# CIN recommendation tower: embedding gathers, three interaction layers, MLP head

A Trainium2 kernel in raw Bass, and a series of changes to it. Each change is traced through the code, then its result is given.

The batch is processed in 16 steps of 64 rows, with five queues coupled only by semaphores. The pool queue gathers embedding rows and multiplies three or four of the 16 tiles in layers 1 and 2; the scalar queue rounds the rows to a high part, copies shifted banks out of PSUM and applies ReLU; the vector queue forms the low part, most products and the sums. The sync queue stores each step's rows to `x0_rows` and `x0_parts` in DRAM and loads them back as broadcasts into `x0bc`, two steps ahead for the store and one for the broadcast. The tensor queue contracts products from the four-slot ring `prod` into `y0_ps`, `y1_ps` and `y2_ps`, and interleaves the shift matmuls of a later step. A final MLP runs in the tail on the pooled sums `z`, and `products`/`products_used`, `shifted`/`shift_copied`, the DMA counts and further semaphores order the queues.

## The inputs

The reference program's inputs, by name, type and shape:

~~~text
dense_ctx: float32 [1024, 16]
ids: int32 [1024, 32]
tbl_0: float32 [12500, 16]
tbl_1: float32 [1250, 16]
tbl_2: float32 [12500, 16]
tbl_3: float32 [125000, 16]
tbl_4: float32 [12500, 16]
tbl_5: float32 [1250, 16]
tbl_6: float32 [1250, 16]
tbl_7: float32 [1000, 16]
tbl_8: float32 [1000, 16]
tbl_9: float32 [1250, 16]
tbl_10: float32 [12500, 16]
tbl_11: float32 [12500, 16]
tbl_12: float32 [125000, 16]
tbl_13: float32 [125000, 16]
tbl_14: float32 [1250, 16]
tbl_15: float32 [12500, 16]
tbl_16: float32 [12500, 16]
tbl_17: float32 [125000, 16]
tbl_18: float32 [1250, 16]
tbl_19: float32 [1000, 16]
tbl_20: float32 [1000, 16]
tbl_21: float32 [125000, 16]
tbl_22: float32 [125000, 16]
tbl_23: float32 [125000, 16]
tbl_24: float32 [125000, 16]
tbl_25: float32 [1000, 16]
tbl_26: float32 [12500, 16]
tbl_27: float32 [125000, 16]
tbl_28: float32 [12500, 16]
tbl_29: float32 [1250, 16]
tbl_30: float32 [125000, 16]
tbl_31: float32 [1000, 16]
W_top1: float32 [208, 512]
b_top1: float32 [512]
W_top2: float32 [512, 256]
b_top2: float32 [256]
W_top3: float32 [256, 1]
L0_rec_W0: float32 [32, 32, 64]
L0_rec_W1: float32 [32, 64, 64]
L0_rec_W2: float32 [32, 64, 64]
~~~

## The kernel

This version passes the check below.

~~~python
from contextlib import ExitStack
import concourse.bass as bass
from concourse import mybir
F32 = mybir.dt.float32
F32R = mybir.dt.float32r
I32 = mybir.dt.int32
ALU = mybir.AluOpType
ACT = mybir.ActivationFunctionType
AX_X = mybir.AxisListType.X
P = 128
BATCH = 1024
FIELDS = 32
DIM = 16
MAPS = 64
DENSE = 16
HID1, HID2 = 512, 256
ROWS = [12500, 1250, 12500, 125000, 12500, 1250, 1250, 1000, 1000, 1250, 12500, 12500, 125000, 125000, 1250,
        12500, 12500, 125000, 1250, 1000, 1000, 125000, 125000, 125000, 125000, 1000, 12500, 125000, 12500,
        1250, 125000, 1000]
COLS = BATCH * DIM
HALF = 512
PAIR = 2 * HALF
STEPS = COLS // PAIR
STEP_B = BATCH // STEPS
HALF_B = STEP_B // 2
QUART = P // FIELDS
GATHERS = STEP_B // QUART
GROUP = 2
TILES = FIELDS * MAPS // P
POOL_TILES = 3
POOL_RANGES = {1: [13, 14, 15], 2: [13, 14, 15, 12]}
POOL_STEP = len(POOL_RANGES[1]) + len(POOL_RANGES[2])
GROUP_TILES = {1: [range(0, 2), range(2, 4), range(4, 6), range(6, 8), range(8, 10), range(10, 12), range(12, 13)],
               2: [range(0, 2), range(2, 4), range(4, 6), range(6, 8), range(8, 10), range(10, 11), range(11, 12)]}
GROUPS = len(GROUP_TILES[1])
LOADS = GROUP_TILES[1]
TWICE = 4
TWICE_GROUPS = TWICE // GROUP
SHIFT_TILES = 4
SHIFT_GROUPS = SHIFT_TILES // GROUP
SHIFT_RANGES = [range(GROUP * g, GROUP * (g + 1)) for g in range(SHIFT_GROUPS)]
LATE = 4
LOW_BEFORE = 5
LATE_LOW_BEFORE = 3
SHIFT_AT = [0, 1, 2, 3, 8, 9, 10, 11]
FIRST_SHIFT_AT = [range(5, 13), range(2, 10)]
SHIFTS_EARLY = 4
X0_BEFORE = 2
POOL_BEFORE = 2
EARLY_GATHERS = 11
FIRST_GATHERS = [(16, 0), (20, 6), (12, 7), (12, 7)]
FIRST_ROWS = len(FIRST_GATHERS) + 3
FIRST_BANKS = 4
BANKS = 2 * SHIFT_TILES
RING = 4
PER_STEP = 2 * GROUPS + SHIFT_GROUPS
X0_LOADS = 16 * QUART
MLP = ([(1, 0, j) for j in range(HID1 // P)] + [(2, 0, j) for j in range(HID2 // P)] +
       [(1, 1, j) for j in range(HID1 // P)] + [(3, 0, 0)] + [(2, 1, j) for j in range(HID2 // P)] + [(3, 1, 0)])
MLP_EARLY = HID1 // P
MLP_BANKS = 4
def first(s):
    return isinstance(s, int) and s == 0
def late(s):
    return isinstance(s, int) and s < LATE
def cin_tower_kernel(nc, table, ids, id_offset, dense_t, w0_a, w0_b, w0_sq, w1, w2, shifts,
                     wt1_a, wt1_b, bt1, wt2, bt2, wt3, x0_rows, x0_parts, out):
    with ExitStack() as ctx:
        def sb(name, shape, dt=F32):
            return ctx.enter_context(nc.sbuf_tensor(name, shape, dt))
        def bank(name):
            return ctx.enter_context(nc.psum_tensor(name, [P, HALF], F32))
        def sem(name):
            return ctx.enter_context(nc.semaphore(name))
        ids_sb = sb("ids_sb", [P, BATCH // QUART], I32)
        off_sb = sb("off_sb", [P, GATHERS], I32)
        row_first = sb("row_first", [P, FIRST_ROWS, GATHERS], I32)
        row_sb = sb("row_sb", [P, 2, GATHERS], I32)
        emb = sb("emb", [P, 2, GATHERS * DIM])
        emb_hi = sb("emb_hi", [P, 2, GATHERS * DIM], F32R)
        emb_lo = sb("emb_lo", [P, 2, GATHERS * DIM], F32R)
        shifts_sb = sb("shifts_sb", [2 * FIELDS, SHIFT_TILES, P], F32R)
        x0hl = sb("x0hl", [2 * FIELDS, PAIR], F32R)
        w0s_sb = sb("w0s_sb", [P, SHIFT_TILES, MAPS])
        wsq_sb = sb("wsq_sb", [P, MAPS])
        w1_sb = sb("w1_sb", [P, TILES, MAPS])
        w2_sb = sb("w2_sb", [P, TILES, MAPS])
        x0x4 = sb("x0x4", [P, PAIR])
        x0sh = sb("x0sh", [P, SHIFT_TILES, PAIR])
        x0bc = sb("x0bc", [P, TILES + TWICE + POOL_TILES, PAIR])
        prod = sb("prod", [P, RING, GROUP, PAIR])
        squares = sb("squares", [P, PAIR])
        pool_prod = sb("pool_prod", [P, len(POOL_RANGES[2]), PAIR])
        shifts_in = pool_prod[0:2 * FIELDS, 0, 0:SHIFT_TILES * P].rearrange("p (t c) -> p t c", c=P)
        w0a_sb = pool_prod[:, 1, 0:SHIFT_TILES * MAPS].rearrange("p (t k) -> p t k", k=MAPS)
        w0b_sb = pool_prod[:, 1, SHIFT_TILES * MAPS:2 * SHIFT_TILES * MAPS].rearrange("p (t k) -> p t k", k=MAPS)
        wsq_in = pool_prod[:, 2, 0:MAPS]
        x1_sb = sb("x1_sb", [P, 2, HALF])
        x2_sb = sb("x2_sb", [P, 2, HALF])
        relu = sb("relu", [P, 3, HALF])
        z = sb("z", [P, 3, STEPS * HALF_B])
        zt_a = x0bc[:, 3, :]
        zt_b = x0bc[0:MAPS + DENSE, 0, :]
        wt1a_sb = x0bc[:, 1, 0:HID1]
        wt1b_sb = x0bc[0:MAPS + DENSE, 1, HID1:2 * HID1]
        wt2_sb = x0bc[:, 2, :].rearrange("p (k n) -> p k n", n=HID2)
        wt3_sb = sb("wt3_sb", [P, HID2 // P])
        bt1_sb = sb("bt1_sb", [P, HID1 // P])
        bt2_sb = sb("bt2_sb", [P, HID2 // P])
        h1 = x0bc[:, 13:15, :].rearrange("p a (b n) -> p (a b) n", b=2)
        h2 = x0bc[:, 15:16, :].rearrange("p a (b n) -> p (a b) n", b=2)
        y_sb = x0bc[96:97, 0, :]
        y0_ps, y1_ps, y2_ps = bank("y0_ps"), bank("y1_ps"), bank("y2_ps")
        shift_ps = bank("shift_ps")
        x1_ps = ctx.enter_context(nc.psum_tensor("x1_ps", [P, 2, HALF], F32))
        x2_ps = ctx.enter_context(nc.psum_tensor("x2_ps", [P, 2, HALF], F32))
        mlp_ps = [y0_ps[:], shift_ps[:], x1_ps[:, 0, :], x1_ps[:, 1, :]]
        ids_in = sem("ids_in")
        weights_in = sem("weights_in")
        mlp_in = sem("mlp_in")
        gathered = [sem(f"gathered{i}") for i in range(2)]
        scratch_out = [sem(f"scratch_out{i}") for i in range(2)]
        x0_in = sem("x0_in")
        x0hl_in = sem("x0hl_in")
        high_done = sem("high_done")
        low_done = sem("low_done")
        shifted = sem("shifted")
        shift_copied = sem("shift_copied")
        bc_in = [sem(f"bc_in{g}") for g in range(GROUPS)]
        bc_pool_in = sem("bc_pool_in")
        rows_done = sem("rows_done")
        w0_ready = sem("w0_ready")
        products = sem("products")
        products_used = sem("products_used")
        pool_products = sem("pool_products")
        pool_products_used = sem("pool_products_used")
        x0_placed = sem("x0_placed")
        squared = sem("squared")
        squares_used = sem("squares_used")
        relu_done = [sem(f"relu{l}_done") for l in range(3)]
        spread_done = [sem(f"spread{l}_done") for l in range(2)]
        copied = [sem(f"copied{l}") for l in range(2)]
        summed = [sem(f"summed{l}") for l in range(3)]
        zt_ready = sem("zt_ready")
        mlp_mm = sem("mlp_mm")
        mlp_act = sem("mlp_act")
        stored = sem("stored")
        def layer0_end(s):
            return SHIFT_GROUPS if first(s) else s * PER_STEP - (GROUPS - SHIFT_GROUPS)
        def layer1_end(s):
            return PER_STEP * s + SHIFT_GROUPS + GROUPS
        def layer2_end(s, last=False):
            return PER_STEP * s + SHIFT_GROUPS + PER_STEP - (SHIFT_GROUPS if last else 0)
        def pool_end(s, l):
            return POOL_STEP * s + (POOL_STEP if l == 2 else len(POOL_RANGES[1]))
        def place(turn, t):
            if turn == 1 and t < TWICE:
                return TILES + t
            if turn == 1 and t >= TILES - POOL_TILES:
                return t + TWICE + POOL_TILES
            return t
        assert PER_STEP % RING == 0
        def slot0(s):
            return 0 if first(s) else (SHIFT_GROUPS + GROUPS) % RING
        SLOT1 = SHIFT_GROUPS % RING
        def slot2(last=False):
            return (SHIFT_GROUPS + GROUPS + (0 if last else SHIFT_GROUPS)) % RING
        def shift_bank(s, k):
            return [shift_ps[:], y1_ps[:], y2_ps[:], x2_ps[:, 0, :]][k % FIRST_BANKS] if first(s) else shift_ps[:]
        block = ctx.enter_context(nc.Block())
        def cols(s):
            return bass.ds(s * PAIR, PAIR)
        @block.sync
        def _(sp):
            sp.dma_start(ids_sb[:], ids).then_inc(ids_in, 16)
            sp.dma_start(off_sb[:], id_offset).then_inc(ids_in, 16)
            for dst, src in ((w0a_sb, w0_a), (w0b_sb, w0_b), (wsq_in, w0_sq), (w1_sb[:], w1), (w2_sb[:], w2),
                             (shifts_in, shifts)):
                sp.dma_start(dst, src).then_inc(weights_in, 16)
            def store_scratch(s, turn):
                sp.wait_ge(low_done, s + 1)
                for rows, part in ((x0_rows[:, cols(s)], emb[:]), (x0_parts[0:FIELDS, cols(s)], emb_hi[:]),
                                   (x0_parts[FIELDS:2 * FIELDS, cols(s)], emb_lo[:])):
                    sp.dma_start(rows.rearrange("f (q c) -> f q c", q=QUART),
                                 part.bitcast(F32)[:, turn, :]).then_inc(scratch_out[turn], 16)
            def load_parts(s, turn, n):
                if not first(s):
                    sp.wait_ge(shifted, s * BANKS)
                sp.wait_ge(scratch_out[turn], n * 48)
                sp.dma_start(x0hl[:].bitcast(F32), x0_parts[:, cols(s)]).then_inc(x0hl_in, 16)
            def load_x0(s):
                for g in range(QUART):
                    sp.dma_start(x0x4[FIELDS * g:FIELDS * (g + 1), :], x0_rows[:, cols(s)]).then_inc(x0_in, 16)
            def load_broadcast(s, turn, tiles, arrived):
                view = x0_rows[:, cols(s)].rearrange("(t h) c -> h t c", h=2)
                a, b = tiles[0], tiles[-1] + 1
                to = place(turn, a)
                for h in range(2):
                    sp.dma_start(x0bc[MAPS * h:MAPS * (h + 1), to:to + b - a, :],
                                 view[h, a:b].unsqueeze(0).to_broadcast([MAPS, b - a, PAIR])).then_inc(arrived, 16)
            def step(s, turn, n=None):
                if not first(s):
                    sp.wait_ge(products, layer2_end(s - 1))
                for g in range(TWICE_GROUPS):
                    load_broadcast(s + 1, 1 - turn, LOADS[g], bc_in[g])
                if not first(s):
                    sp.wait_ge(pool_products, pool_end(s - 1, 2))
                load_broadcast(s + 1, 1 - turn, range(TILES - POOL_TILES, TILES), bc_pool_in)
                if n is not None:
                    store_scratch(s + 2, turn)
                    if not late(s):
                        load_parts(s + 2, turn, n)
                for g in range(TWICE_GROUPS, GROUPS):
                    if g == X0_BEFORE + late(s) and n is not None:
                        sp.wait_ge(products_used, layer0_end(s + 1))
                        load_x0(s + 2)
                    if g < GROUPS - 1:
                        after = max(k for k in range(GROUPS) if set(GROUP_TILES[2][k]) & set(LOADS[g]))
                        sp.wait_ge(products, layer2_end(s) - GROUPS + after + 1)
                    else:
                        sp.wait_ge(pool_products, pool_end(s, 2))
                    load_broadcast(s + 1, 1 - turn, LOADS[g], bc_in[g])
                    if late(s) and g == X0_BEFORE:
                        load_parts(s + 2, turn, n)
            store_scratch(0, 0)
            load_parts(0, 0, 1)
            load_x0(0)
            for g in range(GROUPS):
                if g == 3:
                    sp.wait_ge(gathered[1], 16 * GATHERS)
                load_broadcast(0, 0, LOADS[g], bc_in[g])
                if g == 0:
                    load_broadcast(0, 0, range(TILES - POOL_TILES, TILES), bc_pool_in)
                if g == 3:
                    store_scratch(1, 1)
                if g == 4:
                    load_parts(1, 1, 1)
            sp.wait_ge(products_used, layer0_end(0))
            load_x0(1)
            for s in range(LATE):
                step(s, s % 2, s // 2 + 2)
            with sp.Fori(LATE // 2, STEPS // 2 - 1) as i:
                step(i * 2, 0, i + 2)
                step(i * 2 + 1, 1, i + 2)
            step(STEPS - 2, 0)
            sp.wait_ge(products, layer2_end(STEPS - 2))
            for dst, src in ((wt1a_sb, wt1_a), (wt1b_sb, wt1_b), (wt2_sb, wt2), (wt3_sb[:], wt3),
                             (bt1_sb[:], bt1), (bt2_sb[:], bt2), (zt_b[MAPS:, :], dense_t)):
                sp.dma_start(dst, src).then_inc(mlp_in, 16)
            sp.wait_ge(mlp_act, len(MLP))
            sp.dma_start(out.rearrange("b o -> o b"), y_sb).then_inc(stored, 16)
            sp.wait_ge(stored, 16)
        @block.gpsimd
        def _(pool):
            pool.wait_ge(ids_in, 32)
            def rows(s, turn, n):
                pool.wait_ge(scratch_out[turn], n * 48)
                pool.tensor_tensor(row_sb[:, turn, :], ids_sb[:, bass.ds(s * GATHERS, GATHERS)], off_sb[:],
                                   ALU.add).then_inc(rows_done, 1)
            def gather(turn, row, part):
                for n in range(GATHERS)[part]:
                    pool.indirect_dma_start(emb[:, turn, DIM * n:DIM * (n + 1)], None, table,
                                            bass.IndirectOffsetOnAxis(row[:, n:n + 1], 0)
                                            ).then_inc(gathered[turn], 16)
            def layer(s, turn, l, x, rows_of=None):
                if rows_of is not None:
                    pool.wait_ge(rows_done, rows_of - FIRST_ROWS + 1)
                pool.wait_ge(copied[l - 1], 4 * (s + 1))
                if l == 1:
                    pool.wait_ge(bc_pool_in, 32 * (s + 1))
                before = 0 if first(s) and l == 1 else pool_end(s, 1) if l == 2 else pool_end(s - 1, 2)
                for k, t in enumerate(POOL_RANGES[l]):
                    if k < len(POOL_RANGES[3 - l]) and not first(before):
                        pool.wait_ge(pool_products_used, before - len(POOL_RANGES[3 - l]) + k + 1)
                    pool.tensor_tensor(pool_prod[:, k], x0bc[:, place(turn, t), :],
                                       x[:].rearrange("p h c -> p (h c)"), ALU.mult).then_inc(pool_products, 1)
            def first_gathers(a, b):
                for k in range(a, b):
                    s, n = divmod(k, GATHERS)
                    if s >= 2 and n == 0:
                        pool.wait_ge(scratch_out[s % 2], s // 2 * 48)
                    gather(s % 2, row_first[:, s], slice(n, n + 1))
            def step(s, turn, n):
                row = row_sb[:, 1 - turn]
                rows(s + 3, 1 - turn, n)
                layer(s, turn, 1, x1_sb, s + 3)
                gather(1 - turn, row, slice(0, EARLY_GATHERS))
                layer(s, turn, 2, x2_sb)
                gather(1 - turn, row, slice(EARLY_GATHERS, None))
            pool.tensor_tensor(row_first[:], ids_sb[:, 0:FIRST_ROWS * GATHERS].rearrange("p (s n) -> p s n", n=GATHERS),
                               off_sb[:].unsqueeze(1).to_broadcast([P, FIRST_ROWS, GATHERS]), ALU.add)
            pool.drain()
            done = 2 * GATHERS
            first_gathers(0, done)
            pool.wait_ge(w0_ready, 4)
            for s, counts in enumerate(FIRST_GATHERS):
                for l, x in ((1, x1_sb), (2, x2_sb)):
                    layer(s, s % 2, l, x)
                    first_gathers(done, done + counts[l - 1])
                    done += counts[l - 1]
            assert done == (len(FIRST_GATHERS) + 3) * GATHERS
            with pool.Fori(len(FIRST_GATHERS) // 2, STEPS // 2 - 2) as i:
                step(i * 2, 0, i + 1)
                step(i * 2 + 1, 1, i + 2)
            step(STEPS - 4, 0, STEPS // 2 - 1)
            for s in range(STEPS - 3, STEPS):
                layer(s, s % 2, 1, x1_sb)
                layer(s, s % 2, 2, x2_sb)
        @block.vector
        def _(dve):
            dve.wait_ge(weights_in, 16 * 6)
            dve.tensor_tensor(w0s_sb[:], w0a_sb, w0b_sb, ALU.add).then_inc(w0_ready, 1)
            dve.tensor_scalar(wsq_sb[:], wsq_in, 1.0 / QUART, None, ALU.mult).then_inc(w0_ready, 1)
            dve.wait_ge(w0_ready, 1)
            own = slice(P - FIELDS, P)
            dve.tensor_copy(w0s_sb[own, SHIFT_TILES - 1, :], w0a_sb[own, SHIFT_TILES - 1, :]).then_inc(w0_ready, 1)
            def product(end, slot, count, left, right, fresh=False):
                if not fresh:
                    dve.wait_ge(products_used, end - RING)
                right = right[:].rearrange("p h c -> p (h c)").unsqueeze(1).to_broadcast([P, count, PAIR])
                dve.tensor_tensor(prod[:, slot, 0:count, :], left, right, ALU.mult).then_inc(products, 1)
            def low(s, turn, n):
                dve.wait_ge(high_done, s + 1)
                if not (isinstance(n, int) and n == 1):
                    dve.wait_ge(scratch_out[turn], (n - 1) * 48)
                dve.tensor_tensor(emb_lo[:, turn, :], emb[:, turn, :], emb_hi[:, turn, :].bitcast(F32),
                                  ALU.subtract).then_inc(low_done, 1)
            def layer0(s):
                dve.wait_ge(x0_placed, s + 1)
                for g in range(SHIFT_GROUPS):
                    dve.wait_ge(shift_copied, BANKS * s + 2 * GROUP * (g + 1))
                    end = layer0_end(s) - SHIFT_GROUPS + g + 1
                    product(end, (slot0(s) + g) % RING, GROUP, x0sh[:, GROUP * g:GROUP * (g + 1), :], x1_ps, first(s))
            def layer(s, turn, l, x, slot, end, low_of=None, low_before=LOW_BEFORE):
                dve.wait_ge(spread_done[l - 1], 4 * (s + 1))
                for g in range(GROUPS):
                    if low_of is not None and g == low_before:
                        low(*low_of)
                    if l == 1:
                        dve.wait_ge(bc_in[g], 32 * (s + 1))
                    at, count = place(turn, GROUP_TILES[l][g][0]), len(GROUP_TILES[l][g])
                    product(end - GROUPS + g + 1, (slot + g) % RING, count, x0bc[:, at:at + count, :], x,
                            first(s) and l == 1 and SHIFT_GROUPS + g < RING)
                if low_of is not None and low_before == GROUPS:
                    low(*low_of)
            def sums(s, l):
                dve.wait_ge(relu_done[l], s + 1)
                dve.tensor_reduce(z[:, l, bass.ds(s * HALF_B, HALF_B)],
                                  relu[:, l, :].rearrange("p (b d) -> p b d", d=DIM), AX_X,
                                  ALU.add).then_inc(summed[l], 1)
            def mlp_input(c):
                steps = STEPS // 2
                for l in range(3):
                    dve.wait_ge(summed[l], steps * (c + 1))
                for l, dst in enumerate((zt_a[0:MAPS, :], zt_a[MAPS:P, :], zt_b[0:MAPS, :])):
                    dst = dst[:, HALF * c:HALF * (c + 1)].rearrange("p (s h b) -> p s h b", h=2, b=HALF_B)
                    for h in range(2):
                        src = z[MAPS * h:MAPS * (h + 1), l, steps * HALF_B * c:steps * HALF_B * (c + 1)]
                        dve.tensor_copy(dst[:, :, h, :],
                                        src.rearrange("p (s b) -> p s b", b=HALF_B)).then_inc(zt_ready, 1)
            def step(s, turn, n=None, last=False):
                low_of = None if n is None else (s + 2, turn, n)
                if first(s):
                    layer(0, 0, 1, x1_ps, SLOT1, layer1_end(0), (1, 1, 1), 1)
                else:
                    layer(s, turn, 1, x1_ps, SLOT1, layer1_end(s), None if late(s) else low_of,
                          GROUPS if isinstance(s, int) and s == LATE else LOW_BEFORE)
                sums(s, 0)
                if not first(s):
                    sums(s - 1, 2)
                if last:
                    mlp_input(0)
                else:
                    layer0(s + 1)
                layer(s, turn, 2, x2_ps, slot2(last), layer2_end(s, last),
                      low_of if late(s) else None, LATE_LOW_BEFORE)
                sums(s, 1)
            dve.tensor_copy(shifts_sb[:], shifts_in).then_inc(w0_ready, 1)
            low(0, 0, 1)
            layer0(0)
            for s in range(LATE + 2):
                step(s, s % 2, s // 2 + 2)
            with dve.Fori(LATE // 2 + 1, STEPS // 2 - 1) as i:
                step(i * 2, 0, i + 2)
                step(i * 2 + 1, 1, i + 2)
            step(STEPS - 2, 0)
            step(STEPS - 1, 1, last=True)
            sums(STEPS - 1, 2)
            mlp_input(1)
        @block.scalar
        def _(act):
            def high(s, turn, n):
                act.wait_ge(gathered[turn], n * 16 * GATHERS)
                if not (isinstance(n, int) and n == 1):
                    act.wait_ge(scratch_out[turn], (n - 1) * 48)
                act.activation(emb_hi[:, turn, :], emb[:, turn, :], ACT.Copy).then_inc(high_done, 1)
            def copy_shifts(s, part=slice(None)):
                for k in range(BANKS)[part]:
                    act.wait_ge(shifted, BANKS * s + k + 1)
                    act.activation(x0sh[:, k // 2, HALF * (k % 2):HALF * (k % 2 + 1)], shift_bank(s, k),
                                   ACT.Copy).then_inc(shift_copied, 1)
            def square(s):
                act.wait_ge(x0_in, X0_LOADS * (s + 1))
                if not first(s):
                    act.wait_ge(squares_used, s)
                act.activation(squares[:], x0x4[:], ACT.Square).then_inc(squared, 1)
            def place_x0(s):
                act.wait_ge(x0_in, X0_LOADS * (s + 1))
                if not first(s):
                    act.wait_ge(products, layer1_end(s - 1))
                act.activation(x1_ps[:].rearrange("p h c -> p (h c)"), x0x4[:], ACT.Copy).then_inc(x0_placed, 1)
            def finish(s, l, ps, x=None, x_sb=None):
                if x is not None:
                    for to, done in ((x, spread_done[l]), (x_sb, copied[l])):
                        for h in range(2):
                            for copy in range(2):
                                act.activation(to[MAPS * copy:MAPS * (copy + 1), h, :],
                                               ps[MAPS * h:MAPS * (h + 1), :], ACT.Relu).then_inc(done, 1)
                if not first(s):
                    act.wait_ge(summed[l], s)
                act.activation(relu[:, l, :], ps[:], ACT.Relu).then_inc(relu_done[l], 1)
            def mlp(jobs):
                for n in jobs:
                    layer, c, j = MLP[n]
                    act.wait_ge(mlp_mm, n + 1)
                    ps = mlp_ps[n % MLP_BANKS]
                    if layer == 1:
                        act.activation(h1[:, j, :], ps, ACT.Relu, bias=bt1_sb[:, j:j + 1]).then_inc(mlp_act, 1)
                    elif layer == 2:
                        act.activation(h2[:, j, :], ps, ACT.Relu, bias=bt2_sb[:, j:j + 1]).then_inc(mlp_act, 1)
                    else:
                        act.activation(y_sb[:, HALF * c:HALF * (c + 1)], ps[0:1, :], ACT.Copy).then_inc(mlp_act, 1)
            def step(s, turn=None, n=None, last=False):
                if isinstance(s, int) and s <= LATE:
                    copy_shifts(s + 1)
                if turn is not None and not late(s):
                    high(s + 2, turn, n)
                if not last:
                    square(s + 1)
                    place_x0(s + 1)
                act.wait_ge(products_used, layer1_end(s))
                finish(s, 1, y1_ps, x2_ps, x2_sb)
                if not last:
                    act.wait_ge(products_used, layer0_end(s + 1))
                    if turn is not None and not late(s):
                        copy_shifts(s + 2, slice(0, SHIFTS_EARLY))
                    finish(s + 1, 0, y0_ps, x1_ps, x1_sb)
                if late(s):
                    high(s + 2, turn, n)
                elif turn is not None:
                    copy_shifts(s + 2, slice(SHIFTS_EARLY, None))
                if last:
                    mlp(range(MLP_EARLY))
                act.wait_ge(products_used, layer2_end(s, last))
                finish(s, 2, y2_ps)
            high(0, 0, 1)
            copy_shifts(0, slice(0, BANKS // 2))
            place_x0(0)
            square(0)
            copy_shifts(0, slice(BANKS // 2, None))
            act.wait_ge(products_used, layer0_end(0))
            finish(0, 0, y0_ps, x1_ps, x1_sb)
            high(1, 1, 1)
            for s in range(LATE + 2):
                step(s, s % 2, s // 2 + 2)
            with act.Fori(LATE // 2 + 1, STEPS // 2 - 1) as i:
                step(i * 2, 0, i + 2)
                step(i * 2 + 1, 1, i + 2)
            step(STEPS - 2)
            step(STEPS - 1, last=True)
            mlp(range(MLP_EARLY, len(MLP)))
        @block.tensor
        def _(pe):
            def contract(ps, w, moving, first, final):
                for h in range(2):
                    last = pe.matmul(ps[MAPS * h:MAPS * (h + 1), :], w, moving[:, HALF * h:HALF * (h + 1)],
                                     start=first, stop=final)
                return last
            def shift(s, k):
                if k == 0:
                    pe.wait_ge(x0hl_in, 16 * (s + 1))
                if not first(s):
                    pe.wait_ge(shift_copied, BANKS * s + k)
                elif k >= FIRST_BANKS:
                    pe.wait_ge(shift_copied, k - FIRST_BANKS + 1)
                pe.matmul(shift_bank(s, k), shifts_sb[:, k // 2, :], x0hl[:, HALF * (k % 2):HALF * (k % 2 + 1)],
                          start=True, stop=True).then_inc(shifted, 1)
            def groups(end, slot, tiles, ps, w, start, pool_end=None, pool_tiles=(), shifts_of=None, shift_at=()):
                for g, group in enumerate(tiles):
                    k = g - POOL_BEFORE
                    if 0 <= k < len(pool_tiles):
                        pe.wait_ge(pool_products, pool_end - len(pool_tiles) + k + 1)
                        contract(ps, w[:, pool_tiles[k], :], pool_prod[:, k, :], False,
                                 False).then_inc(pool_products_used, 1)
                    pe.wait_ge(products, end - len(tiles) + g + 1)
                    for t in group:
                        if shifts_of is not None and t in shift_at:
                            shift(shifts_of, shift_at.index(t))
                        last = contract(ps, w[:, t, :], prod[:, (slot + g) % RING, t - group[0], :],
                                        start and t == 0, g == len(tiles) - 1 and t == group[-1])
                    last.then_inc(products_used, 1)
            def layer0(s):
                if not first(s):
                    pe.wait_ge(relu_done[0], s)
                pe.wait_ge(squared, s + 1)
                contract(y0_ps, wsq_sb[:], squares[:], True, False).then_inc(squares_used, 1)
                groups(layer0_end(s), slot0(s), SHIFT_RANGES, y0_ps, w0s_sb, False)
            def layer(s, l, ps, w, slot, end, shifts_of=None):
                if not first(s):
                    pe.wait_ge(relu_done[l], s)
                groups(end, slot, GROUP_TILES[l], ps, w, True, pool_end(s, l), POOL_RANGES[l], shifts_of,
                       FIRST_SHIFT_AT[0 if first(s) else 1] if l == 1 else SHIFT_AT)
            def mlp(jobs):
                for n in jobs:
                    layer, c, j = MLP[n]
                    ps = mlp_ps[n % MLP_BANKS]
                    if n >= MLP_BANKS:
                        pe.wait_ge(mlp_act, n - MLP_BANKS + 1)
                    if layer == 1:
                        b = slice(HALF * c, HALF * (c + 1))
                        out_f = slice(P * j, P * (j + 1))
                        pe.wait_ge(zt_ready, 6 * (c + 1))
                        pe.matmul(ps, wt1a_sb[:, out_f], zt_a[:, b], start=True, stop=False)
                        pe.matmul(ps, wt1b_sb[:, out_f], zt_b[:, b], start=False, stop=True).then_inc(mlp_mm, 1)
                        continue
                    pe.wait_ge(mlp_act, max(i for i in range(n) if MLP[i][:2] == (layer - 1, c)) + 1)
                    w, x, ks, rows = ((wt2_sb[:, :, P * j:P * (j + 1)], h1, HID1 // P, P) if layer == 2 else
                                      (wt3_sb[:].unsqueeze(2), h2, HID2 // P, 1))
                    for k in range(ks):
                        last = pe.matmul(ps[0:rows, :], w[:, k, :], x[:, k, :], start=k == 0, stop=k == ks - 1)
                    last.then_inc(mlp_mm, 1)
            def step(s, more=True, last=False):
                layer(s, 1, y1_ps, w1_sb, SLOT1, layer1_end(s), s + 1 if isinstance(s, int) and s <= LATE else None)
                if last:
                    pe.wait_ge(mlp_in, 16 * 7)
                    pe.wait_ge(relu_done[0], STEPS)
                    mlp(range(MLP_EARLY))
                else:
                    layer0(s + 1)
                layer(s, 2, y2_ps, w2_sb, slot2(last), layer2_end(s, last),
                      s + 2 if more and not late(s) else None)
            pe.wait_ge(w0_ready, 4)
            pe.wait_ge(weights_in, 16 * 6)
            for k in range(BANKS):
                shift(0, k)
            layer0(0)
            for s in range(LATE + 1):
                step(s)
            with pe.Fori(LATE + 1, STEPS - 2) as s:
                step(s)
            step(STEPS - 2, more=False)
            step(STEPS - 1, more=False, last=True)
            mlp(range(MLP_EARLY, len(MLP)))
def kernel(**inputs):
    import numpy as np
    import concourse.bacc as bacc
    from concourse.bass_utils import run_bass_kernel_spmd
    get = {k: np.asarray(v) for k, v in inputs.items()}
    w0 = get["L0_rec_W0"]
    m = np.arange(FIELDS)
    shift = QUART * np.arange(SHIFT_TILES)[None, None, :] + np.arange(QUART)[:, None, None] + 1
    other = (m[None, :, None] + shift) % FIELDS
    own = np.broadcast_to(m[None, :, None], other.shape)
    pick = other.reshape(P, SHIFT_TILES).T[None] == m[:, None, None]
    offsets = np.concatenate([[0], np.cumsum(ROWS)[:-1]]).astype(np.int32)
    def rows_of(w):
        return w.reshape(TILES, P, MAPS).transpose(1, 0, 2)
    arrays = {
        "table": np.concatenate([get[f"tbl_{f}"] for f in range(FIELDS)], axis=0),
        "ids": get["ids"].T.reshape(FIELDS, STEPS, QUART, GATHERS).transpose(0, 2, 1, 3).reshape(P, -1),
        "id_offset": np.repeat(offsets, QUART)[:, None].repeat(GATHERS, axis=1),
        "dense_t": get["dense_ctx"].T,
        "w0_a": w0[own, other].reshape(P, SHIFT_TILES, MAPS),
        "w0_b": w0[other, own].reshape(P, SHIFT_TILES, MAPS),
        "w0_sq": np.tile(w0[m, m], (QUART, 1)),
        "w1": rows_of(get["L0_rec_W1"]),
        "w2": rows_of(get["L0_rec_W2"]),
        "shifts": np.tile(pick.astype(np.float32), (2, 1, 1)),
        "wt1_a": get["W_top1"][0:P],
        "wt1_b": get["W_top1"][P:],
        "bt1": get["b_top1"].reshape(HID1 // P, P).T,
        "wt2": get["W_top2"].reshape(HID1 // P, P, HID2).transpose(1, 0, 2),
        "bt2": get["b_top2"].reshape(HID2 // P, P).T,
        "wt3": get["W_top3"].reshape(HID2 // P, P).T,
    }
    arrays = {k: np.ascontiguousarray(a) for k, a in arrays.items()}
    nc = bacc.Bacc("TRN2", target_bir_lowering=False, num_devices=1)
    args = [nc.dram_tensor(k, a.shape, mybir.dt.from_np(a.dtype), kind="ExternalInput").ap()
            for k, a in arrays.items()]
    x0_rows = nc.dram_tensor("x0_rows", [FIELDS, COLS], F32, kind="Internal").ap()
    x0_parts = nc.dram_tensor("x0_parts", [2 * FIELDS, COLS], F32, kind="Internal").ap()
    out = nc.dram_tensor("out", [BATCH, 1], F32, kind="ExternalOutput").ap()
    cin_tower_kernel(nc, *args, x0_rows, x0_parts, out)
    r = run_bass_kernel_spmd(nc, [arrays], core_ids=[0])
    return r.results[0]["out"]
~~~

## The check

Each version is built for the chip and then run in the instruction-level simulator with its race detector on. The run must end, and the outputs must be finite and agree with the reference within bounds. A version can fail by a data race (a PSUM bank conflict among them), a semaphore race, a deadlock, NaN or inf, wrong values, a read of memory that it has not written, or a refusal by the build. The simulator fills memory that was never written with NaN and refuses most reads of bytes that still belong to an earlier tile.

## Change 1, to the kernel above

~~~diff
--- before.py
+++ after.py
@@ -39,7 +39,7 @@
 SHIFT_TILES = 4
 SHIFT_GROUPS = SHIFT_TILES // GROUP
 SHIFT_RANGES = [range(GROUP * g, GROUP * (g + 1)) for g in range(SHIFT_GROUPS)]
-LATE = 4
+LATE = 2
 LOW_BEFORE = 5
 LATE_LOW_BEFORE = 3
 SHIFT_AT = [0, 1, 2, 3, 8, 9, 10, 11]
@@ -206,12 +206,11 @@
                 if not first(s):
                     sp.wait_ge(pool_products, pool_end(s - 1, 2))
                 load_broadcast(s + 1, 1 - turn, range(TILES - POOL_TILES, TILES), bc_pool_in)
-                if n is not None:
+                if n is not None and not late(s):
                     store_scratch(s + 2, turn)
-                    if not late(s):
-                        load_parts(s + 2, turn, n)
+                    load_parts(s + 2, turn, n)
                 for g in range(TWICE_GROUPS, GROUPS):
-                    if g == X0_BEFORE + late(s) and n is not None:
+                    if g == X0_BEFORE and n is not None and not late(s):
                         sp.wait_ge(products_used, layer0_end(s + 1))
                         load_x0(s + 2)
                     if g < GROUPS - 1:
@@ -220,8 +219,11 @@
                     else:
                         sp.wait_ge(pool_products, pool_end(s, 2))
                     load_broadcast(s + 1, 1 - turn, LOADS[g], bc_in[g])
-                    if late(s) and g == X0_BEFORE:
-                        load_parts(s + 2, turn, n)
+                if late(s):
+                    store_scratch(s + 2, turn)
+                    load_parts(s + 2, turn, n)
+                    sp.wait_ge(products_used, layer0_end(s + 1))
+                    load_x0(s + 2)
             store_scratch(0, 0)
             load_parts(0, 0, 1)
             load_x0(0)
@@ -237,9 +239,9 @@
                     load_parts(1, 1, 1)
             sp.wait_ge(products_used, layer0_end(0))
             load_x0(1)
-            for s in range(LATE):
-                step(s, s % 2, s // 2 + 2)
-            with sp.Fori(LATE // 2, STEPS // 2 - 1) as i:
+            step(0, 0, 2)
+            step(1, 1, 2)
+            with sp.Fori(1, STEPS // 2 - 1) as i:
                 step(i * 2, 0, i + 2)
                 step(i * 2 + 1, 1, i + 2)
             step(STEPS - 2, 0)
@@ -341,8 +343,6 @@
                     at, count = place(turn, GROUP_TILES[l][g][0]), len(GROUP_TILES[l][g])
                     product(end - GROUPS + g + 1, (slot + g) % RING, count, x0bc[:, at:at + count, :], x,
                             first(s) and l == 1 and SHIFT_GROUPS + g < RING)
-                if low_of is not None and low_before == GROUPS:
-                    low(*low_of)
             def sums(s, l):
                 dve.wait_ge(relu_done[l], s + 1)
                 dve.tensor_reduce(z[:, l, bass.ds(s * HALF_B, HALF_B)],
@@ -363,8 +363,7 @@
                 if first(s):
                     layer(0, 0, 1, x1_ps, SLOT1, layer1_end(0), (1, 1, 1), 1)
                 else:
-                    layer(s, turn, 1, x1_ps, SLOT1, layer1_end(s), None if late(s) else low_of,
-                          GROUPS if isinstance(s, int) and s == LATE else LOW_BEFORE)
+                    layer(s, turn, 1, x1_ps, SLOT1, layer1_end(s), None if late(s) else low_of)
                 sums(s, 0)
                 if not first(s):
                     sums(s - 1, 2)
@@ -378,9 +377,9 @@
             dve.tensor_copy(shifts_sb[:], shifts_in).then_inc(w0_ready, 1)
             low(0, 0, 1)
             layer0(0)
-            for s in range(LATE + 2):
-                step(s, s % 2, s // 2 + 2)
-            with dve.Fori(LATE // 2 + 1, STEPS // 2 - 1) as i:
+            step(0, 0, 2)
+            step(1, 1, 2)
+            with dve.Fori(1, STEPS // 2 - 1) as i:
                 step(i * 2, 0, i + 2)
                 step(i * 2 + 1, 1, i + 2)
             step(STEPS - 2, 0)
@@ -461,9 +460,9 @@
             act.wait_ge(products_used, layer0_end(0))
             finish(0, 0, y0_ps, x1_ps, x1_sb)
             high(1, 1, 1)
-            for s in range(LATE + 2):
+            for s in range(4):
                 step(s, s % 2, s // 2 + 2)
-            with act.Fori(LATE // 2 + 1, STEPS // 2 - 1) as i:
+            with act.Fori(2, STEPS // 2 - 1) as i:
                 step(i * 2, 0, i + 2)
                 step(i * 2 + 1, 1, i + 2)
             step(STEPS - 2)
~~~

The change lowers `LATE` to 2, moves the scratch store, parts load and `x0x4` load of the sync queue's late steps behind their broadcasts, and starts several loops earlier. Two things are to be checked: whether `low` before group 5 of vector step 2 can get its `high_done` while scalar runs `copy_shifts(3)` first, and whether `x0_rows` for each step is stored before `load_broadcast` reads it.

Scalar step 2 has the Python int 2 for `s`, so `s <= LATE` holds and `copy_shifts(3)` precedes `high(4, 0, 3)`. The copies need `shifted` at 25 to 32. The tensor queue issues `shift(3, k)` at tiles 2 to 9 of layer 1 of step 2, in groups 1 to 4, which need `products` up to 39. Vector issues products 35 to 39, groups 0 to 4, before it waits in `low(4)`. The copies therefore finish. `high(4)` then needs `gathered[0]` at 768 and `scratch_out[0]` at 96, from gathers behind pool's layer 1 of step 2 and from `store_scratch(2)`; neither needs a group 5 product.

Every `store_scratch` on the sync queue is followed by a `load_parts` for the same step, and that holds `sp.wait_ge(scratch_out[turn], n * 48)`. For step 2 the count is 96, the three stores of step 0 plus three of step 2. Steps 0 and 1 each wait for 48 in the prologue. The trailing `if late(s):` block keeps this pair, and `load_broadcast` of that step comes only in the next sync `step`, so each read follows a completed store.

Verdict: it passes the check.

Result: the version passed the check.

## Change 2, to the kernel above

~~~diff
--- before.py
+++ after.py
@@ -363,8 +363,7 @@
                 if first(s):
                     layer(0, 0, 1, x1_ps, SLOT1, layer1_end(0), (1, 1, 1), 1)
                 else:
-                    layer(s, turn, 1, x1_ps, SLOT1, layer1_end(s), None if late(s) else low_of,
-                          GROUPS if isinstance(s, int) and s == LATE else LOW_BEFORE)
+                    layer(s, turn, 1, x1_ps, SLOT1, layer1_end(s), low_of)
                 sums(s, 0)
                 if not first(s):
                     sums(s - 1, 2)
@@ -372,8 +371,7 @@
                     mlp_input(0)
                 else:
                     layer0(s + 1)
-                layer(s, turn, 2, x2_ps, slot2(last), layer2_end(s, last),
-                      low_of if late(s) else None, LATE_LOW_BEFORE)
+                layer(s, turn, 2, x2_ps, slot2(last), layer2_end(s, last), low_of if first(s) else None)
                 sums(s, 1)
             dve.tensor_copy(shifts_sb[:], shifts_in).then_inc(w0_ready, 1)
             low(0, 0, 1)
~~~

The change places `low(s + 2)` before group 5 of layer 1 in every vector step up to 13 but step 0, which keeps it in layer 2, now before group 5. Two things are to be checked: whether scalar can reach `high(s + 2)` in steps 1 to 3 without products vector issues after `low`, and whether `high(6)` can follow `copy_shifts(5)` while vector waits before group 5 of step 4.

With `LATE` at 4, scalar steps 1 to 3 run `high(s + 2, turn, n)` only under the later `if late(s):`, behind `place_x0(s + 1)`. In step 1 that is `place_x0(2)`, which waits for `products` at `layer1_end(1)`, 25. Vector's layer 1 of step 1 makes products 19 to 25, and group 5 is product 24. `low(3)` now stands before it and waits for `high_done` at 4.

The first part of scalar step 1 does pass: `copy_shifts(2)` needs shifts at tiles 2 to 9, groups 1 to 4, hence products up to 23. Then scalar waits for product 25. Vector, with 23 issued, waits for `high(3)`, which is behind scalar's wait. Tensor waits for product 24, and the sync queue waits in `store_scratch(3, 1)` for `low_done` at 4. The circle is closed between vector and scalar.

In step 4 `high(6)` follows `copy_shifts(5)` without passing `place_x0(5)`. Its shifts need products up to 71, groups 0 to 4, which precede `low(6)`, and step 6's gathers follow pool's layers of step 3. That place makes no circle, but vector never leaves step 1.

Verdict: it deadlocks.

Result: the version deadlocked.

~~~text
DeadlockException: Deadlock detected!
simulate(): machine quiescent with 41 timeline(s) still parked — deadlock:
  core 0 I-1371: parked on SemWait { wait: SyncWait { sync_type: semaphore, id: 109, ant_name: Some("high_done"), wait_mode: sem_ge_imm, wait_value: Some(4), wait_reg: None }, receive_overhead_ns: 11 }
  core 0 I-141: parked on SemWait { wait: SyncWait { sync_type: semaphore, id: 110, ant_name: Some("low_done"), wait_mode: sem_ge_imm, wait_value: Some(4), wait_reg: None }, receive_overhead_ns: 0 }
  core 0 I-2088: parked on SemWait { wait: SyncWait { sync_type: semaphore, id: 123, ant_name: Some("products"), wait_mode: sem_ge_imm, wait_value: Some(25), wait_reg: None }, receive_overhead_ns: 8 }
[cut]
~~~

## Change 3, on top of change 1

~~~diff
--- before.py
+++ after.py
@@ -47,9 +47,8 @@
 SHIFTS_EARLY = 4
 X0_BEFORE = 2
 POOL_BEFORE = 2
-EARLY_GATHERS = 11
+EARLY_GATHERS = 9
 FIRST_GATHERS = [(16, 0), (20, 6), (12, 7), (12, 7)]
-FIRST_ROWS = len(FIRST_GATHERS) + 3
 FIRST_BANKS = 4
 BANKS = 2 * SHIFT_TILES
 RING = 4
@@ -59,6 +58,7 @@
        [(1, 1, j) for j in range(HID1 // P)] + [(3, 0, 0)] + [(2, 1, j) for j in range(HID2 // P)] + [(3, 1, 0)])
 MLP_EARLY = HID1 // P
 MLP_BANKS = 4
+FIRST_ROWS = 3
 def first(s):
     return isinstance(s, int) and s == 0
 def late(s):
@@ -128,7 +128,6 @@
         shift_copied = sem("shift_copied")
         bc_in = [sem(f"bc_in{g}") for g in range(GROUPS)]
         bc_pool_in = sem("bc_pool_in")
-        rows_done = sem("rows_done")
         w0_ready = sem("w0_ready")
         products = sem("products")
         products_used = sem("products_used")
@@ -257,35 +256,34 @@
             pool.wait_ge(ids_in, 32)
             def rows(s, turn, n):
                 pool.wait_ge(scratch_out[turn], n * 48)
-                pool.tensor_tensor(row_sb[:, turn, :], ids_sb[:, bass.ds(s * GATHERS, GATHERS)], off_sb[:],
-                                   ALU.add).then_inc(rows_done, 1)
+                pool.tensor_tensor(row_sb[:, turn, :], ids_sb[:, bass.ds(s * GATHERS, GATHERS)], off_sb[:], ALU.add)
+                pool.drain()
             def gather(turn, row, part):
                 for n in range(GATHERS)[part]:
                     pool.indirect_dma_start(emb[:, turn, DIM * n:DIM * (n + 1)], None, table,
                                             bass.IndirectOffsetOnAxis(row[:, n:n + 1], 0)
                                             ).then_inc(gathered[turn], 16)
-            def layer(s, turn, l, x, rows_of=None):
-                if rows_of is not None:
-                    pool.wait_ge(rows_done, rows_of - FIRST_ROWS + 1)
+            def layer(s, turn, l, x):
                 pool.wait_ge(copied[l - 1], 4 * (s + 1))
                 if l == 1:
                     pool.wait_ge(bc_pool_in, 32 * (s + 1))
-                before = 0 if first(s) and l == 1 else pool_end(s, 1) if l == 2 else pool_end(s - 1, 2)
+                if not (first(s) and l == 1):
+                    pool.wait_ge(pool_products_used, pool_end(s, 1) if l == 2 else pool_end(s - 1, 2))
                 for k, t in enumerate(POOL_RANGES[l]):
-                    if k < len(POOL_RANGES[3 - l]) and not first(before):
-                        pool.wait_ge(pool_products_used, before - len(POOL_RANGES[3 - l]) + k + 1)
                     pool.tensor_tensor(pool_prod[:, k], x0bc[:, place(turn, t), :],
                                        x[:].rearrange("p h c -> p (h c)"), ALU.mult).then_inc(pool_products, 1)
             def first_gathers(a, b):
                 for k in range(a, b):
                     s, n = divmod(k, GATHERS)
-                    if s >= 2 and n == 0:
-                        pool.wait_ge(scratch_out[s % 2], s // 2 * 48)
-                    gather(s % 2, row_first[:, s], slice(n, n + 1))
+                    if s >= FIRST_ROWS and n == 0:
+                        rows(s, s % 2, s // 2)
+                    elif s == 2 and n == 0:
+                        pool.wait_ge(scratch_out[0], 48)
+                    gather(s % 2, row_first[:, s] if s < FIRST_ROWS else row_sb[:, s % 2], slice(n, n + 1))
             def step(s, turn, n):
                 row = row_sb[:, 1 - turn]
+                layer(s, turn, 1, x1_sb)
                 rows(s + 3, 1 - turn, n)
-                layer(s, turn, 1, x1_sb, s + 3)
                 gather(1 - turn, row, slice(0, EARLY_GATHERS))
                 layer(s, turn, 2, x2_sb)
                 gather(1 - turn, row, slice(EARLY_GATHERS, None))
~~~

The change precomputes three steps of row indices, replaces `rows_done` with a drain after each later `row_sb` computation, and makes each pool layer after the first wait once for all earlier pool products to be used. Two things are to be checked: whether `row_sb[:, turn]` is rewritten only after the gathers reading it have finished, and whether the single `pool_products_used` wait can always be met by the tensor queue.

`rows(s, turn, n)` waits for `scratch_out[turn]` at `n * 48` before it writes `row_sb[:, turn, :]`, and every call has n equal to s // 2: `rows(5, 1, 2)` waits for 96, and pool step 4 calls `rows(7, 1, 3)`. That count includes `store_scratch(s - 2)`, which waited for `low(s - 2)`, which waited for `high(s - 2)`, which waited for all `16 * GATHERS` increments of that step. The old gathers have finished. In the other direction `pool.drain()` stands between the write and the new gathers; the Trainium skill's page "PSUM — Partial Sum Buffer" says a drain waits for the engine to go fully idle.

Layer 2 of step s waits for `pool_products_used` at 7s + 3. It first waited for `copied[1]`, raised after `products_used` reached `layer1_end(s)`, so tensor's three pool contractions before groups 2 to 4 were already issued.

Layer 1 waits for 7s, four contractions before groups 2 to 5 of tensor's previous layer 2. Their pool products are already issued. The gathers behind `low(2)`, `low(3)` and the shifts in those layers all stand earlier on the pool queue, so the wait is always met.

Verdict: it passes the check.

Result: the version passed the check.
